# A change to a kernel

A Trainium2 kernel in raw Bass for eight cores. Each change is traced through the code before it is run; then its result is given, and at the end why.

## The inputs

From the reference program:

~~~python
kernel_name = 'mk_seq_postln_d1_jaxref_1024_5a8452'
~~~

The reference program's inputs, by name, type and shape, before any split over the cores:

~~~text
L0_attn_x: float32 [8, 4096, 1024]
L0_attn_Wq: float32 [1024, 1024]
L0_attn_Wk: float32 [1024, 1024]
L0_attn_Wv: float32 [1024, 2048]
L0_attn_Wg: float32 [1024, 2048]
L0_attn_gk_w1: float32 [1024, 16]
L0_attn_gk_w2: float32 [16, 1024]
L0_attn_gk_b2: float32 [1024]
L0_attn_g_norm_w: float32 [512]
L0_attn_Wo: float32 [2048, 1024]
L0_ffn_W_r: float32 [1024, 1024]
L0_ffn_W_k: float32 [1024, 1024]
L0_ffn_W_v: float32 [1024, 1024]
L0_ffn_mu_r: float32 [1024]
L0_ffn_mu_k: float32 [1024]
~~~

## The kernel

This version passes the check below. Parts that the changes do not touch are left out, as marked.

~~~python
import numpy as np
from contextlib import ExitStack
import concourse.bass as bass
import concourse.mybir as mybir
from concourse.bass_utils import run_bass_kernel_spmd
F32 = mybir.dt.float32
BF16 = mybir.dt.bfloat16
AF = mybir.ActivationFunctionType
ALU = mybir.AluOpType
L = 4096
D = 1024
T = 256
NT = L // T
EPS = 1e-5
LN16 = np.float32(np.log(16.0))
S116 = np.float32(1.0 / 16.0)
INV_D = float(1.0 / D)
def build_program():
    nc = bass.Bass("TRN2", target_bir_lowering=False)
    dt = nc.dram_tensor
    x_d = dt("x", [L, D], F32, kind="ExternalInput")
    xt_d = dt("xt", [NT, 128, 2048], F32, kind="ExternalInput")
    wv_d = dt("wv", [4, 128, 4096], F32, kind="ExternalInput")
    wg_d = dt("wg", [4, 128, 4096], F32, kind="ExternalInput")
# ... lines 25 to 44 left out
    with ExitStack() as ES:
        def sem(name):
            return ES.enter_context(nc.semaphore(name))
        def sems(name, n):
            return [sem(f"{name}{k}") for k in range(n)]
        ident = ES.enter_context(nc.sbuf_tensor("ident_s", [128, 128], BF16))
        gnw = ES.enter_context(nc.sbuf_tensor("gnw_s", [128, 4], F32))
        mur = ES.enter_context(nc.sbuf_tensor("mur_s", [128, 8], F32))
        muk = ES.enter_context(nc.sbuf_tensor("muk_s", [128, 8], F32))
        mhalf = ES.enter_context(nc.sbuf_tensor("mhalf", [128, 2], F32))
        with ExitStack() as P1:
            def sb(name, cols, dt_, rows=128):
                return P1.enter_context(nc.sbuf_tensor(name, [rows, cols], dt_))
            WV = sb("WV", 16384, BF16)
            WQ = sb("WQ", 8192, BF16)
            WK = sb("WK", 8192, BF16)
            WG = sb("WG", 16384, BF16)
            XT = [sb("XT0", 2048, BF16), sb("XT1", 2048, BF16)]
            F1 = sb("F1", 2048, F32)
            F2 = sb("F2", 2048, F32)
            SM = sb("SM", 2048, BF16)
            KS = sb("KS", 2048, BF16)
            S = sb("S", 4096, F32)
            V, SG = [None, None], [None, None]
            V[0], SG[0] = sb("V0", 4096, BF16), sb("SG0", 4096, BF16)
            QT = sb("QT", 2048, BF16)
            KT = sb("KT", 2048, BF16)
            PM = sb("PM", 1536, BF16)
            V[1], SG[1] = sb("V1", 4096, BF16), sb("SG1", 4096, BF16)
            SB = sb("SB", 4096, BF16)
            WS = sb("WS", 1024, F32)
            WSB = sb("WSB", 1024, BF16)
            SQJ = sb("SQJ", 1024, BF16)
# ... lines 78 to 82 left out
            EAC = [sb("EAC0", 8, F32), sb("EAC1", 8, F32), sb("EAC2", 8, F32)]
            ssq = sb("ssq", 8, F32)
            rln = sb("rln", 8, F32)
            rms = sb("rms", 8, F32)
        with ExitStack() as P2:
            def sb2(name, cols, dt_):
                return P2.enter_context(nc.sbuf_tensor(name, [128, cols], dt_))
            WO = sb2("WO", 16384, BF16)
# ... lines 91 to 93 left out
            OT = [sb2("OT0", 4096, BF16), sb2("OT1", 4096, BF16)]
            XB = [sb2("XB0", 2048, F32), sb2("XB1", 2048, F32)]
            U = [sb2("U0", 2048, F32), sb2("U1", 2048, F32), sb2("U2", 2048, F32)]
            SJ = sb2("SJ", 2048, BF16)
            ln1 = sb2("ln1", 16, F32)
            ln2 = sb2("ln2", 16, F32)
            YB = sb2("YB", 2048, BF16)
            YT = [sb2("YT0", 8 * 272, BF16), sb2("YT1", 8 * 272, BF16)]
            DY = sb2("DY", 2048, BF16)
            XR = sb2("XR", 2048, BF16)
            XK = sb2("XK", 2048, BF16)
            KA = sb2("KA", 2048, BF16)
            RK = sb2("RK", 1024, F32)
            SI = sb2("SI", 2048, F32)
            W = [sb2("W0", 2048, F32), sb2("W1", 2048, F32)]
        PX = [ES.enter_context(nc.psum_tensor(f"PX{k}", [128, 1024], F32)) for k in range(2)]
        PY = [ES.enter_context(nc.psum_tensor(f"PY{k}", [128, 1024], F32)) for k in range(2)]
        PR = [PY[0], PY[1], PX[0], PX[1]]
        s_cst, s_c2, s_gw = sem("s_cst"), sem("s_c2"), sem("s_gw")
        s_wv, s_wg, s_wq, s_wk = sems("s_wv", 4), sems("s_wg", 4), sems("s_wq", 2), sems("s_wk", 2)
        s_xt = sems("s_xt", 2)
        s_init = sem("s_init")
        s_wsl, s_wsm, s_wss, s_wcv = sem("s_wsl"), sem("s_wsm"), sem("s_wss"), sem("s_wcv")
        s_z1, s_z, s_vp, s_gp, s_qp, s_kp = sem("s_z1"), sem("s_z"), sem("s_vp"), sem("s_gp"), sem("s_qp"), sem("s_kp")
        s_a, s_o, s_kt, s_st = sem("s_a"), sem("s_o"), sem("s_kt"), sem("s_st")
        s_z1b, s_ez, s_ln, s_cum, s_em, s_eac, s_ep = (
            sem("s_z1b"), sem("s_ez"), sem("s_ln"), sem("s_cum"), sem("s_em"), sem("s_eac"), sem("s_ep"))
        s_va, s_vd, s_sg, s_qe, s_ke = sem("s_va"), sem("s_vd"), sem("s_sg"), sem("s_qe"), sem("s_ke")
        s_sta, s_mid = sem("s_sta"), sem("s_mid")
        s_pm, s_sq, s_rl, s_rr, s_og, s_ktc, s_su, s_sb = (
            sem("s_pm"), sem("s_sq"), sem("s_rl"), sem("s_rr"), sem("s_og"), sem("s_ktc"), sem("s_su"), sem("s_sb"))
        s_kst = sems("s_kst", 2)
# ... lines 126 to 134 left out
        def wait(E, s, v):
            if v > 0:
                E.wait_ge(s, v)
        YSLOT = {}
        for j in range(NT + 1):
            if j == 0:
                names = ["gk", "Z0", "Z1"]
            elif j == 1:
                names = ["gk", "Z0", "Z1", "kt0", "kt1", "st0", "st1", "st2", "st3", "A0", "A1", "o0", "o1", "o2", "o3"]
            elif j < NT:
                names = ["gk", "A0", "A1", "o0", "o1", "st0", "st1", "o2", "st2", "st3", "o3"]
            else:
                names = ["A0", "A1", "o0", "o1", "o2", "o3"]
            for nm in names:
                YSLOT[(j, nm)] = len(YSLOT) % 2
        def py(j, nm):
            return PY[YSLOT[(j, nm)]]
        def tensor_program(E):
            def tok_major(ps, w, xt, tb, half):
                for ng in range(2):
                    blk = half * 2 + ng
                    for kc in range(8):
                        mm = E.matmul(ps[:, ng * 512:(ng + 1) * 512],
                                      xt[:, kc * 256 + tb * 128:kc * 256 + tb * 128 + 128],
                                      w[:, blk * 4096 + kc * 512:blk * 4096 + kc * 512 + 512],
                                      start=(kc == 0), stop=(kc == 7))
                return mm
            def block_major(ps, w, xt, blk):
                for tb in range(2):
                    for kc in range(8):
                        mm = E.matmul(ps[:, tb * 512:(tb + 1) * 512],
                                      xt[:, kc * 256 + tb * 128:kc * 256 + tb * 128 + 128],
                                      w[:, blk * 4096 + kc * 512:blk * 4096 + kc * 512 + 512],
                                      start=(kc == 0), stop=(kc == 7))
                return mm
            def key_major(ps, w, sw, xt, half, first):
                if first:
                    E.wait_ge(sw[half], 16)
                for m4 in range(4):
                    for kc in range(8):
                        mm = E.matmul(ps[:, m4 * 256:(m4 + 1) * 256],
                                      w[:, half * 4096 + kc * 512 + m4 * 128:half * 4096 + kc * 512 + m4 * 128 + 128],
                                      xt[:, kc * 256:(kc + 1) * 256], start=(kc == 0), stop=(kc == 7))
                return mm
            def scores(j, s, hp):
                ps = py(j, f"A{hp}")
                whole = s in (0, NT - 1)
                E.wait_ge(s_qe, 2 * s + hp + 1)
                E.wait_ge(s_ke, 2 * s + hp + 1)
                for h2 in range(2):
                    for kc2 in range(2):
                        c = (hp * 4 + h2 * 2 + kc2) * 256
                        n = 256 if whole else 128
                        E.matmul(ps[:, h2 * 512 + 128:h2 * 512 + 128 + n], KT[:, c:c + 128], QT[:, c:c + n],
                                 start=(kc2 == 0), stop=(kc2 == 1))
                    for kc2 in range(2):
                        c = (hp * 4 + h2 * 2 + kc2) * 256
                        mm = E.matmul(ps[:, h2 * 512:h2 * 512 + 128], KT[:, c + 128:c + 256],
                                      QT[:, c + 128:c + 256], start=False, stop=(kc2 == 1),
                                      skip_group_check=True)
                mm.then_inc(s_a, 1)
            def chunk_out(j, s, h):
                ps = py(j, f"o{h}")
                E.wait_ge(s_pm, 2 * s + h // 2 + 1)
                if s > 0:
                    E.wait_ge(s_sb, 4 * (s - 1) + h + 1)
                v = V[s % 2]
                for tb in range(2):
                    if s > 0:
                        for kc2 in range(2):
                            c = 2 * h + kc2
                            E.matmul(ps[:, tb * 512:(tb + 1) * 512], QT[:, c * 256 + tb * 128:c * 256 + tb * 128 + 128],
                                     SB[:, c * 512:(c + 1) * 512], start=(kc2 == 0), stop=False)
                    for sk in range(tb + 1):
                        bi = (1, 2, 0)[tb + sk]
                        mm = E.matmul(ps[:, tb * 512:(tb + 1) * 512],
                                      PM[:, h * 384 + bi * 128:h * 384 + (bi + 1) * 128],
                                      v[:, sk * 2048 + h * 512:sk * 2048 + (h + 1) * 512],
                                      start=(s == 0 and sk == 0), stop=(sk == tb))
                mm.then_inc(s_o, 1)
            def half_out(j, s, u):
# ... lines 216 to 223 left out
                for h2 in range(2):
# ... lines 225 to 230 left out
                    mm = E.matmul(ps[:, h2 * 512:(h2 + 1) * 512],
                                  PM[:, h * 384 + (1 - tb) * 128:h * 384 + (1 - tb) * 128 + 128],
                                  v[:, tb * 2048 + h * 512:tb * 2048 + (h + 1) * 512], start=False, stop=True)
                mm.then_inc(s_o, 1)
            def key_transposes(hp):
                ps = py(1, f"kt{hp}")
                E.wait_ge(s_ke, hp + 1)
                for c4 in range(4):
                    for sk in range(2):
                        c = (hp * 4 + c4) * 256 + sk * 128
                        mm = E.matmul(ps[:, c4 * 256 + sk * 128:c4 * 256 + sk * 128 + 128], KT[:, c:c + 128],
                                      ident[:, :], start=True, stop=True)
                mm.then_inc(s_kt, 1)
            def first_state(h):
                ps = py(1, f"st{h}")
                E.wait_ge(s_ktc, h // 2 + 1)
                for kc2 in range(2):
                    for sk in range(2):
                        mm = E.matmul(ps[:, kc2 * 512:(kc2 + 1) * 512],
                                      KS[:, (2 * h + kc2) * 256 + sk * 128:(2 * h + kc2) * 256 + sk * 128 + 128],
                                      V[0][:, sk * 2048 + h * 512:sk * 2048 + (h + 1) * 512],
                                      start=(sk == 0), stop=(sk == 1))
                mm.then_inc(s_st, 1)
# ... lines 254 to 265 left out
            def low_rank(j):
                xt = XT[j % 2]
                E.wait_ge(s_xt[j % 2], 16 * (j // 2 + 1))
                for kc in range(8):
                    g = 32 * (kc % 4)
                    mm = E.matmul(py(j, "gk")[g:g + 32, 0:256], gw1[:, kc * 32:(kc + 1) * 32],
                                  xt[:, kc * 256:(kc + 1) * 256], start=(kc < 4), stop=(kc >= 4))
                mm.then_inc(s_z1, 1)
            def gate_logits(ps, half):
                for m4 in range(4):
                    m = half * 4 + m4
                    mm = E.matmul(ps[:, m4 * 256:(m4 + 1) * 256], gw2[:, m * 128:(m + 1) * 128],
                                  z1b[:, :], start=True, stop=True)
                mm.then_inc(s_z, 1)
            def v_unit(j, n):
                return tok_major(PX[n % 2], WV, XT[j % 2], n % 2, n // 2).then_inc(s_vp, 1)
            def g_unit(j, n):
                return tok_major(PX[n % 2], WG, XT[j % 2], n % 2, n // 2).then_inc(s_gp, 1)
            def q_unit(j, half):
                key_major(PX[half], WQ, s_wq, XT[j % 2], half, j == 0).then_inc(s_qp, 1)
            def k_unit(j, half):
                key_major(PX[half], WK, s_wk, XT[j % 2], half, j == 0).then_inc(s_kp, 1)
            def v_block(t, b):
                if b > 0:
                    E.wait_ge((s_vd, s_va)[t], b)
                block_major(PX[t], WV, XT[t], b).then_inc(s_vp, 1)
            def g_block(t, b):
                block_major(PX[t], WG, XT[t], b).then_inc(s_gp, 1)
            E.wait_ge(s_xt[0], 16)
            E.wait_ge(s_wv[0], 16)
            v_block(0, 0)
            E.wait_ge(s_xt[1], 16)
            v_block(1, 0)
            E.wait_ge(s_gw, 32)
            E.wait_ge(s_init, 2)
            low_rank(0)
            E.wait_ge(s_wv[1], 16)
            v_block(0, 1)
            E.wait_ge(s_z1b, 1)
            gate_logits(py(0, "Z0"), 0)
            gate_logits(py(0, "Z1"), 1)
            v_block(1, 1)
            E.wait_ge(s_wv[2], 16)
            v_block(0, 2)
            v_block(1, 2)
            E.wait_ge(s_wv[3], 16)
            v_block(0, 3)
            v_block(1, 3)
            for b in range(4):
                E.wait_ge(s_wg[b], 16)
                if b == 0:
                    E.wait_ge(s_vd, 4)
                else:
                    E.wait_ge(s_sg, 2 * b - 1)
                g_block(0, b)
                if b == 0:
                    E.wait_ge(s_va, 4)
                else:
                    E.wait_ge(s_sg, 2 * b)
                g_block(1, b)
            E.wait_ge(s_sg, 7)
            k_unit(0, 0)
            E.wait_ge(s_sg, 8)
            k_unit(0, 1)
            E.wait_ge(s_ez, 1)
            low_rank(1)
            E.wait_ge(s_z1b, 2)
            E.wait_ge(s_ez, 2)
            gate_logits(py(1, "Z0"), 0)
            gate_logits(py(1, "Z1"), 1)
            E.wait_ge(s_cst, 32)
            E.wait_ge(s_ez, 3)
            key_transposes(0)
            E.wait_ge(s_ez, 4)
            key_transposes(1)
            E.wait_ge(s_ke, 1)
            q_unit(0, 0)
            first_state(0)
            E.wait_ge(s_ktc, 2)
            first_state(1)
            E.wait_ge(s_ke, 2)
            q_unit(0, 1)
            E.wait_ge(s_su, 2)
            first_state(2)
            E.wait_ge(s_su, 4)
            first_state(3)
            E.wait_ge(s_qe, 1)
            k_unit(1, 0)
            E.wait_ge(s_su, 6)
            scores(1, 0, 0)
            E.wait_ge(s_su, 8)
            scores(1, 0, 1)
            E.wait_ge(s_qe, 2)
            k_unit(1, 1)
            chunk_out(1, 0, 0)
            E.wait_ge(s_pm, 2)
            chunk_out(1, 0, 1)
            E.wait_ge(s_ke, 3)
            q_unit(1, 0)
            E.wait_ge(s_og, 2)
            chunk_out(1, 0, 2)
            E.wait_ge(s_og, 4)
            chunk_out(1, 0, 3)
            E.wait_ge(s_ke, 4)
            q_unit(1, 1)
            for j in range(2, NT):
                s = j - 1
                if j == 2:
                    E.wait_ge(s_og, 6)
                else:
                    E.wait_ge(s_su, 8 * s)
                low_rank(j)
                E.wait_ge(s_og, 8 * s)
                scores(j, s, 0)
                if j == 2:
                    E.wait_ge(s_qe, 3)
                else:
                    E.wait_ge(s_ke, 2 * j - 1)
                v_unit(j, 0)
                E.wait_ge(s_z1b, j + 1)
                if j == 2:
                    E.wait_ge(s_qe, 4)
                else:
                    E.wait_ge(s_ke, 2 * j)
                gate_logits(PX[1], 0)
                scores(j, s, 1)
# ... lines 392 to 530 left out
        def scalar_program(E):
# ... lines 532 to 535 left out
            def v_block_copy(b):
                E.wait_ge(s_vp, 2 * b + 2)
                E.copy(V[1][:, :].rearrange("p (a c) -> p a c", a=2)[:, :, b * 512:(b + 1) * 512],
                       PX[1][:, :].rearrange("p (a c) -> p a c", a=2)).then_inc(s_va, 1)
            def norm(j, s, h):
                ps = py(j, f"o{h}")
                E.wait_ge(s_o, 4 * s + h + 1)
                for tb in range(2):
                    wait(E, s_sq, 8 * s + 2 * h + tb - 1)
                    E.activation(SQJ[:, tb * 512:(tb + 1) * 512], ps[:, tb * 512:(tb + 1) * 512], AF.Square,
                                 accum_out=ssq[:, 2 * h + tb:2 * h + tb + 1]).then_inc(s_sq, 1)
                E.wait_ge(s_sq, 8 * s + 2 * h + 2)
                E.activation(rln[:, 2 * h:2 * h + 2], ssq[:, 2 * h:2 * h + 2], AF.Ln,
                             scale=np.float32(1.0 / 512.0), bias=np.float32(EPS)).then_inc(s_rl, 1)
                E.wait_ge(s_rl, 4 * s + h + 1)
                E.activation(rms[:, 2 * h:2 * h + 2], rln[:, 2 * h:2 * h + 2], AF.Exp,
                             scale=np.float32(-0.5)).then_inc(s_rr, 1)
            def k_copy(hp):
                E.wait_ge(s_kt, hp + 1)
                E.copy(KS[:, hp * 1024:(hp + 1) * 1024], py(1, f"kt{hp}")[:, :]).then_inc(s_ktc, 1)
            def low_rank_copy(j):
                E.wait_ge(s_z1, j + 1)
                wait(E, s_z, 2 * j)
                E.activation(z1b[:, :], py(j, "gk")[:, 0:256], AF.Identity, bias=zb[:, 0:1]).then_inc(s_z1b, 1)
            def logits_exp(j, ps, half):
                wait(E, s_ke, 2 * j)
                E.wait_ge(s_z, 2 * j + half + 1)
                E.activation(F1[:, half * 1024:(half + 1) * 1024], ps[:, :], AF.Exp,
                             scale=np.float32(-1.0)).then_inc(s_ez, 1)
            def logits_ln(j):
                E.wait_ge(s_ez, 2 * j + 2)
                E.activation(F1[:, :], F1[:, :], AF.Ln, bias=np.float32(1.0)).then_inc(s_ln, 1)
            def decay_q(j):
                E.wait_ge(s_cum, j + 1)
                wait(E, s_qe, 2 * j)
                E.activation(F2[:, :], F1[:, :], AF.Exp, scale=-S116, bias=-LN16).then_inc(s_em, 1)
            def decay_k(j):
                wait(E, s_su, 8 * (j - 1))
                E.activation(EAC[j % 3][:, :], F1[:, 255::256], AF.Exp, scale=-S116).then_inc(s_eac, 1)
                E.wait_ge(s_eac, j + 1)
                E.wait_ge(s_em, j + 1)
                E.activation(F1[:, :], F1[:, :], AF.Exp, scale=S116).then_inc(s_ep, 1)
            def gate(j, n):
                E.wait_ge(s_gp, 4 * j + n + 1)
                if n == 0:
                    for u in range(4):
                        E.wait_ge(s_os[j % 2][u], 16 * (j // 2))
                E.activation(SG[j % 2][:, (n % 2) * 2048 + (n // 2) * 1024:(n % 2) * 2048 + (n // 2) * 1024 + 1024],
                             PX[n % 2][:, :], AF.Silu).then_inc(s_sg, 1)
            def gate_block(t, b):
                E.wait_ge(s_gp, 2 * b + t + 1)
                E.activation(SG[t][:, :].rearrange("p (a c) -> p a c", a=2)[:, :, b * 512:(b + 1) * 512],
                             PX[t][:, :].rearrange("p (a c) -> p a c", a=2), AF.Silu).then_inc(s_sg, 1)
            def first_state(h):
                E.wait_ge(s_st, h + 1)
                ps = py(1, f"st{h}")
                for kc2 in range(2):
                    c = 2 * h + kc2
                    ins = E.activation(SB[:, c * 512:(c + 1) * 512], ps[:, kc2 * 512:(kc2 + 1) * 512], AF.Identity,
                                       scale=EAC[0][:, c:c + 1])
                ins.then_inc(s_sb, 1)
                E.copy(S[:, h * 1024:(h + 1) * 1024], ps[:, :]).then_inc(s_su, 2)
            E.wait_ge(s_init, 3)
            v_block_copy(0)
            low_rank_copy(0)
            logits_exp(0, py(0, "Z0"), 0)
            logits_exp(0, py(0, "Z1"), 1)
            logits_ln(0)
            v_block_copy(1)
            v_block_copy(2)
            decay_q(0)
            decay_k(0)
            v_block_copy(3)
            for b in range(4):
                gate_block(0, b)
                gate_block(1, b)
            low_rank_copy(1)
            logits_exp(1, py(1, "Z0"), 0)
            logits_exp(1, py(1, "Z1"), 1)
            k_copy(0)
            k_copy(1)
            logits_ln(1)
            for h in range(4):
                first_state(h)
            decay_q(1)
            decay_k(1)
            for h in range(4):
                norm(1, 0, h)
            for j in range(2, NT):
                s = j - 1
                low_rank_copy(j)
# ... lines 627 to 689 left out
        def vector_program(E):
# ... lines 691 to 701 left out
            def v_block_copy(b):
                E.wait_ge(s_vp, 2 * b + 1)
                E.tensor_copy(V[0][:, :].rearrange("p (a c) -> p a c", a=2)[:, :, b * 512:(b + 1) * 512],
                              PX[0][:, :].rearrange("p (a c) -> p a c", a=2)).then_inc(s_vd, 1)
            def masked(j, s, hp):
                E.wait_ge(s_a, 2 * s + hp + 1)
                n = 384 if s in (0, NT - 1) else 256
                E.tensor_tensor(PM[:, hp * 768:(hp + 1) * 768].rearrange("p (a b) -> p a b", a=2)[:, :, 0:n],
                                py(j, f"A{hp}")[:, :].rearrange("p (a b) -> p a b", a=2)[:, :, 0:n],
                                mask3[:, 0:n].unsqueeze(1).broadcast_to([128, 2, n]),
                                ALU.mult).then_inc(s_pm, 1)
            def gated(j, s, h):
                ps = py(j, f"o{h}")
                E.wait_ge(s_rr, 4 * s + h + 1)
                for tb in range(2):
                    g = SG[s % 2][:, tb * 2048 + h * 512:tb * 2048 + (h + 1) * 512]
                    E.scalar_tensor_tensor(g, ps[:, tb * 512:(tb + 1) * 512], rms[:, 2 * h + tb:2 * h + tb + 1], g,
                                           ALU.mult, ALU.mult).then_inc(s_og, 1)
            def half_gated(j, s, u):
# ... lines 721 to 723 left out
                for h2 in range(2):
                    h = 2 * hp + h2
                    g = SG[s % 2][:, tb * 2048 + h * 512:tb * 2048 + (h + 1) * 512]
                    E.scalar_tensor_tensor(g, ps[:, h2 * 512:(h2 + 1) * 512], rms[:, 2 * u + h2:2 * u + h2 + 1], g,
                                           ALU.mult, ALU.mult).then_inc(s_og, 1)
            def sums(j):
                E.wait_ge(s_ln, j + 1)
                for kc in range(8):
                    ins = E.tensor_tensor_scan(F1[:, kc * 256:(kc + 1) * 256], F1[:, kc * 256:(kc + 1) * 256],
                                               F1[:, kc * 256:(kc + 1) * 256], 0.0, ALU.add, ALU.bypass)
                ins.then_inc(s_cum, 1)
            def mid_state(j, s, h):
                E.wait_ge(s_sta, 4 * (s - 1) + h + 1)
                E.wait_ge(s_o, 4 * s + (0 if h < 2 else 3))
                for kc2 in range(2):
                    c = 2 * h + kc2
                    ins = E.scalar_tensor_tensor(SM[:, (c % 4) * 512:(c % 4 + 1) * 512], S[:, c * 512:(c + 1) * 512],
                                                 EAC[(s - 1) % 3][:, c:c + 1],
                                                 py(j, f"st{h}")[:, kc2 * 512:(kc2 + 1) * 512], ALU.mult, ALU.add)
                ins.then_inc(s_mid, 1)
# ... lines 744 to 759 left out
            def queries(j, half):
                sl = slice(half * 1024, (half + 1) * 1024)
                E.wait_ge(s_em, j + 1)
                E.wait_ge(s_qp, 2 * j + half + 1)
                wait(E, s_o, 4 * (j - 2) + 3 + half if j > 2 else 0)
                E.tensor_tensor(QT[:, sl], PX[half][:, :], F2[:, sl], ALU.mult).then_inc(s_qe, 1)
            def keys(j):
                E.wait_ge(s_ep, j + 1)
                for half in range(2):
                    sl = slice(half * 1024, (half + 1) * 1024)
                    E.wait_ge(s_kp, 2 * j + half + 1)
                    if j == 1:
                        E.wait_ge(s_a, half + 1)
                        E.wait_ge(s_kt, half + 1)
                    elif j > 1:
                        E.wait_ge(s_kst[half], 16 * (j - 1))
                    E.tensor_tensor(KT[:, sl], PX[half][:, :], F1[:, sl], ALU.mult).then_inc(s_ke, 1)
            v_block_copy(0)
            v_block_copy(1)
            sums(0)
            v_block_copy(2)
            v_block_copy(3)
            keys(0)
            queries(0, 0)
            sums(1)
            queries(0, 1)
            E.wait_ge(s_cst, 32)
            masked(1, 0, 0)
            masked(1, 0, 1)
            keys(1)
            gated(1, 0, 0)
            gated(1, 0, 1)
            queries(1, 0)
            gated(1, 0, 2)
            gated(1, 0, 3)
            queries(1, 1)
            E.wait_ge(s_su, 8)
            for j in range(2, NT):
                s = j - 1
                masked(j, s, 0)
# ... lines 800 to 913 left out
        def gpsimd_program(E):
            def load_xt(j):
                E.dma_start(out=XT[j % 2][:, :], in_=xt_d[j, :, :]).then_inc(s_xt[j % 2], 16)
            def load_v(b):
                E.dma_start(out=WV[:, b * 4096:(b + 1) * 4096], in_=wv_d[b, :, :]).then_inc(s_wv[b], 16)
            load_xt(0)
            load_v(0)
            load_xt(1)
            E.dma_start(out=gw1[:, :], in_=gw1_d[:, :]).then_inc(s_gw, 16)
            E.dma_start(out=gw2[:, :], in_=gw2_d[:, :]).then_inc(s_gw, 16)
            load_v(1)
            load_v(2)
            load_v(3)
            for b in range(4):
                E.dma_start(out=WG[:, b * 4096:(b + 1) * 4096], in_=wg_d[b, :, :]).then_inc(s_wg[b], 16)
            for b in range(2):
                E.dma_start(out=WK[:, b * 4096:(b + 1) * 4096], in_=wk_d[b, :, :]).then_inc(s_wk[b], 16)
            E.dma_start(out=mask3[:, :], in_=mask_d[:, :]).then_inc(s_cst, 16)
            E.dma_start(out=ident[:, :], in_=ident_d[:, :]).then_inc(s_cst, 16)
            for b in range(2):
                E.dma_start(out=WQ[:, b * 4096:(b + 1) * 4096], in_=wq_d[b, :, :]).then_inc(s_wq[b], 16)
            E.wait_ge(s_qp, 2)
            load_xt(2)
            E.wait_ge(s_c2, 64)
            for j in range(NT):
                if 1 < j < NT - 1:
                    E.wait_ge(s_kp, 2 * j)
                    E.wait_ge(s_qp, 2 * j)
                    load_xt(j + 1)
                E.wait_ge(s_wsl, 16 * (j + 1))
                wait(E, s_wss, 16 * j)
# ... lines 945 to 974 left out
        def sync_program(E):
# ... lines 976 to 987 left out
                E.dma_start(out=o_d[s * T + tb * 128:s * T + tb * 128 + 128, hp * 1024:(hp + 1) * 1024],
                            in_=SG[s % 2][:, tb * 2048 + hp * 1024:tb * 2048 + (hp + 1) * 1024]
                            ).then_inc(s_os[s % 2][u], 16)
            E.wait_ge(s_wq[1], 16)
            for j in range(NT):
                wait(E, s_wsm, j)
                E.dma_start(out=WS[:, :], in_=wo_d[j, :, :]).then_inc(s_wsl, 16)
                if j > 1:
# ... lines 996 to 1067 left out
    def blocks(w, nb):
        n = w.shape[1] // nb
        return np.ascontiguousarray(w.reshape(8, 128, nb, n).transpose(2, 1, 0, 3).reshape(nb, 128, 8 * n))
# ... lines 1071 to 1105 left out
~~~

## The check

Each version is built for the chip and then run in the instruction-level simulator with its race detector on. The run must end, and the outputs must be finite and agree with the reference within bounds. A version can fail by a data race, a semaphore race, a deadlock, NaN or inf, wrong values, a read of memory that it has not written, or a refusal by the build. The simulator fills memory that was never written with NaN and refuses most reads of bytes that still belong to an earlier tile.

## Change 1, to the kernel above

~~~diff
--- before.py
+++ after.py
@@ -106,12 +106,18 @@
             RK = sb2("RK", 1024, F32)
             SI = sb2("SI", 2048, F32)
             W = [sb2("W0", 2048, F32), sb2("W1", 2048, F32)]
+        KT0, QT0 = SM, SB
+        FK = [F1, S[:, 0:2048], F1]
+        FQ = [F2, S[:, 2048:4096], F2]
+        def decays(F, j):
+            return F[j] if j < 2 else F[2]
         PX = [ES.enter_context(nc.psum_tensor(f"PX{k}", [128, 1024], F32)) for k in range(2)]
         PY = [ES.enter_context(nc.psum_tensor(f"PY{k}", [128, 1024], F32)) for k in range(2)]
         PR = [PY[0], PY[1], PX[0], PX[1]]
         s_cst, s_c2, s_gw = sem("s_cst"), sem("s_c2"), sem("s_gw")
         s_wv, s_wg, s_wq, s_wk = sems("s_wv", 4), sems("s_wg", 4), sems("s_wq", 2), sems("s_wk", 2)
         s_xt = sems("s_xt", 2)
+        s_wva, s_wvb = sems("s_wva", 4), sems("s_wvb", 2)
         s_init = sem("s_init")
         s_wsl, s_wsm, s_wss, s_wcv = sem("s_wsl"), sem("s_wsm"), sem("s_wss"), sem("s_wcv")
         s_z1, s_z, s_vp, s_gp, s_qp, s_kp = sem("s_z1"), sem("s_z"), sem("s_vp"), sem("s_gp"), sem("s_qp"), sem("s_kp")
@@ -140,7 +146,7 @@
             if j == 0:
                 names = ["gk", "Z0", "Z1"]
             elif j == 1:
-                names = ["gk", "Z0", "Z1", "kt0", "kt1", "st0", "st1", "st2", "st3", "A0", "A1", "o0", "o1", "o2", "o3"]
+                names = ["gk", "Z0", "Z1", "kt0", "kt1", "A0", "A1", "st0", "o0", "st1", "o1", "st2", "o2", "st3", "o3"]
             elif j < NT:
                 names = ["gk", "A0", "A1", "o0", "o1", "st0", "st1", "o2", "st2", "st3", "o3"]
             else:
@@ -149,6 +155,7 @@
                 YSLOT[(j, nm)] = len(YSLOT) % 2
         def py(j, nm):
             return PY[YSLOT[(j, nm)]]
+        GORDER = [(0, 0), (1, 0), (0, 1), (1, 1), (0, 2), (0, 3), (1, 2), (1, 3)]
         def tensor_program(E):
             def tok_major(ps, w, xt, tb, half):
                 for ng in range(2):
@@ -159,9 +166,9 @@
                                       w[:, blk * 4096 + kc * 512:blk * 4096 + kc * 512 + 512],
                                       start=(kc == 0), stop=(kc == 7))
                 return mm
-            def block_major(ps, w, xt, blk):
-                for tb in range(2):
-                    for kc in range(8):
+            def block_major(ps, w, xt, blk, kcs=range(8)):
+                for tb in range(2):
+                    for kc in kcs:
                         mm = E.matmul(ps[:, tb * 512:(tb + 1) * 512],
                                       xt[:, kc * 256 + tb * 128:kc * 256 + tb * 128 + 128],
                                       w[:, blk * 4096 + kc * 512:blk * 4096 + kc * 512 + 512],
@@ -179,18 +186,19 @@
             def scores(j, s, hp):
                 ps = py(j, f"A{hp}")
                 whole = s in (0, NT - 1)
-                E.wait_ge(s_qe, 2 * s + hp + 1)
-                E.wait_ge(s_ke, 2 * s + hp + 1)
+                kt, qt = (KT0, QT0) if s == 0 else (KT, QT)
+                E.wait_ge(s_qe, 2 * s + hp + 1 if s > 1 else 1 + 2 * hp if s == 0 else 2 + 2 * hp)
+                E.wait_ge(s_ke, 2 * s + hp + 1 if s > 1 else 1 + 2 * hp if s == 0 else 2 + 2 * hp)
                 for h2 in range(2):
                     for kc2 in range(2):
                         c = (hp * 4 + h2 * 2 + kc2) * 256
                         n = 256 if whole else 128
-                        E.matmul(ps[:, h2 * 512 + 128:h2 * 512 + 128 + n], KT[:, c:c + 128], QT[:, c:c + n],
+                        E.matmul(ps[:, h2 * 512 + 128:h2 * 512 + 128 + n], kt[:, c:c + 128], qt[:, c:c + n],
                                  start=(kc2 == 0), stop=(kc2 == 1))
                     for kc2 in range(2):
                         c = (hp * 4 + h2 * 2 + kc2) * 256
-                        mm = E.matmul(ps[:, h2 * 512:h2 * 512 + 128], KT[:, c + 128:c + 256],
-                                      QT[:, c + 128:c + 256], start=False, stop=(kc2 == 1),
+                        mm = E.matmul(ps[:, h2 * 512:h2 * 512 + 128], kt[:, c + 128:c + 256],
+                                      qt[:, c + 128:c + 256], start=False, stop=(kc2 == 1),
                                       skip_group_check=True)
                 mm.then_inc(s_a, 1)
             def chunk_out(j, s, h):
@@ -234,11 +242,11 @@
                 mm.then_inc(s_o, 1)
             def key_transposes(hp):
                 ps = py(1, f"kt{hp}")
-                E.wait_ge(s_ke, hp + 1)
+                E.wait_ge(s_ke, 2 * hp + 1)
                 for c4 in range(4):
                     for sk in range(2):
                         c = (hp * 4 + c4) * 256 + sk * 128
-                        mm = E.matmul(ps[:, c4 * 256 + sk * 128:c4 * 256 + sk * 128 + 128], KT[:, c:c + 128],
+                        mm = E.matmul(ps[:, c4 * 256 + sk * 128:c4 * 256 + sk * 128 + 128], KT0[:, c:c + 128],
                                       ident[:, :], start=True, stop=True)
                 mm.then_inc(s_kt, 1)
             def first_state(h):
@@ -282,109 +290,119 @@
             def g_unit(j, n):
                 return tok_major(PX[n % 2], WG, XT[j % 2], n % 2, n // 2).then_inc(s_gp, 1)
             def q_unit(j, half):
-                key_major(PX[half], WQ, s_wq, XT[j % 2], half, j == 0).then_inc(s_qp, 1)
+                key_major(PX[half if j > 1 else j], WQ, s_wq, XT[j % 2], half, j == 0).then_inc(s_qp, 1)
             def k_unit(j, half):
-                key_major(PX[half], WK, s_wk, XT[j % 2], half, j == 0).then_inc(s_kp, 1)
-            def v_block(t, b):
+                key_major(PX[half if j > 1 else j], WK, s_wk, XT[j % 2], half, j == 0).then_inc(s_kp, 1)
+            def v_block(t, b, kcs=range(8)):
                 if b > 0:
                     E.wait_ge((s_vd, s_va)[t], b)
-                block_major(PX[t], WV, XT[t], b).then_inc(s_vp, 1)
-            def g_block(t, b):
-                block_major(PX[t], WG, XT[t], b).then_inc(s_gp, 1)
+                return block_major(PX[t], WV, XT[t], b, kcs)
+            def g_block(n):
+                t, b = GORDER[n]
+                if t == 0:
+                    E.wait_ge(s_wg[b], 16)
+                if n < 2:
+                    E.wait_ge(s_qe, 3 + n)
+                else:
+                    E.wait_ge(s_sg, n - 1)
+                block_major(PX[n % 2], WG, XT[t], b).then_inc(s_gp, 1)
             E.wait_ge(s_xt[0], 16)
-            E.wait_ge(s_wv[0], 16)
-            v_block(0, 0)
+            for part in range(4):
+                E.wait_ge(s_wva[part], 16)
+                mm = v_block(0, 0, (2 * part, 2 * part + 1))
+            mm.then_inc(s_vp, 1)
             E.wait_ge(s_xt[1], 16)
-            v_block(1, 0)
+            v_block(1, 0).then_inc(s_vp, 1)
             E.wait_ge(s_gw, 32)
             E.wait_ge(s_init, 2)
             low_rank(0)
-            E.wait_ge(s_wv[1], 16)
-            v_block(0, 1)
+            E.wait_ge(s_wvb[0], 16)
+            v_block(0, 1, range(4))
             E.wait_ge(s_z1b, 1)
             gate_logits(py(0, "Z0"), 0)
             gate_logits(py(0, "Z1"), 1)
-            v_block(1, 1)
-            E.wait_ge(s_wv[2], 16)
-            v_block(0, 2)
-            v_block(1, 2)
-            E.wait_ge(s_wv[3], 16)
-            v_block(0, 3)
-            v_block(1, 3)
-            for b in range(4):
-                E.wait_ge(s_wg[b], 16)
-                if b == 0:
-                    E.wait_ge(s_vd, 4)
-                else:
-                    E.wait_ge(s_sg, 2 * b - 1)
-                g_block(0, b)
-                if b == 0:
-                    E.wait_ge(s_va, 4)
-                else:
-                    E.wait_ge(s_sg, 2 * b)
-                g_block(1, b)
-            E.wait_ge(s_sg, 7)
-            k_unit(0, 0)
-            E.wait_ge(s_sg, 8)
-            k_unit(0, 1)
+            E.wait_ge(s_wvb[1], 16)
+            v_block(0, 1, range(4, 8)).then_inc(s_vp, 1)
+            v_block(1, 1).then_inc(s_vp, 1)
             E.wait_ge(s_ez, 1)
             low_rank(1)
+            E.wait_ge(s_wv[2], 16)
+            v_block(0, 2).then_inc(s_vp, 1)
             E.wait_ge(s_z1b, 2)
             E.wait_ge(s_ez, 2)
             gate_logits(py(1, "Z0"), 0)
             gate_logits(py(1, "Z1"), 1)
+            v_block(1, 2).then_inc(s_vp, 1)
+            E.wait_ge(s_wv[3], 16)
+            v_block(0, 3).then_inc(s_vp, 1)
+            v_block(1, 3).then_inc(s_vp, 1)
+            E.wait_ge(s_vd, 4)
+            k_unit(0, 0)
+            E.wait_ge(s_va, 4)
+            k_unit(1, 0)
             E.wait_ge(s_cst, 32)
             E.wait_ge(s_ez, 3)
             key_transposes(0)
+            E.wait_ge(s_ke, 1)
+            k_unit(0, 1)
+            E.wait_ge(s_ke, 2)
+            k_unit(1, 1)
             E.wait_ge(s_ez, 4)
             key_transposes(1)
-            E.wait_ge(s_ke, 1)
             q_unit(0, 0)
+            E.wait_ge(s_ke, 4)
+            q_unit(1, 0)
+            E.wait_ge(s_ktc, 1)
+            scores(1, 0, 0)
+            E.wait_ge(s_qe, 1)
+            q_unit(0, 1)
+            E.wait_ge(s_qe, 2)
+            q_unit(1, 1)
+            E.wait_ge(s_ktc, 2)
+            scores(1, 0, 1)
+            g_block(0)
+            E.wait_ge(s_pm, 1)
             first_state(0)
-            E.wait_ge(s_ktc, 2)
+            g_block(1)
+            E.wait_ge(s_pm, 2)
+            chunk_out(1, 0, 0)
+            E.wait_ge(s_su, 2)
+            E.wait_ge(s_sb, 1)
             first_state(1)
-            E.wait_ge(s_ke, 2)
-            q_unit(0, 1)
-            E.wait_ge(s_su, 2)
+            g_block(2)
+            E.wait_ge(s_og, 2)
+            chunk_out(1, 0, 1)
+            E.wait_ge(s_su, 4)
+            E.wait_ge(s_sb, 2)
             first_state(2)
-            E.wait_ge(s_su, 4)
+            g_block(3)
+            g_block(4)
+            E.wait_ge(s_og, 4)
+            chunk_out(1, 0, 2)
+            E.wait_ge(s_su, 6)
+            E.wait_ge(s_sb, 3)
             first_state(3)
-            E.wait_ge(s_qe, 1)
-            k_unit(1, 0)
-            E.wait_ge(s_su, 6)
-            scores(1, 0, 0)
-            E.wait_ge(s_su, 8)
-            scores(1, 0, 1)
-            E.wait_ge(s_qe, 2)
-            k_unit(1, 1)
-            chunk_out(1, 0, 0)
-            E.wait_ge(s_pm, 2)
-            chunk_out(1, 0, 1)
-            E.wait_ge(s_ke, 3)
-            q_unit(1, 0)
-            E.wait_ge(s_og, 2)
-            chunk_out(1, 0, 2)
-            E.wait_ge(s_og, 4)
+            g_block(5)
+            E.wait_ge(s_og, 6)
             chunk_out(1, 0, 3)
-            E.wait_ge(s_ke, 4)
-            q_unit(1, 1)
+            g_block(6)
+            g_block(7)
             for j in range(2, NT):
                 s = j - 1
+                E.wait_ge(s_su, 8 * s)
                 if j == 2:
-                    E.wait_ge(s_og, 6)
-                else:
-                    E.wait_ge(s_su, 8 * s)
+                    E.wait_ge(s_sb, 4)
                 low_rank(j)
                 E.wait_ge(s_og, 8 * s)
                 scores(j, s, 0)
                 if j == 2:
-                    E.wait_ge(s_qe, 3)
+                    E.wait_ge(s_sg, 7)
                 else:
                     E.wait_ge(s_ke, 2 * j - 1)
                 v_unit(j, 0)
                 E.wait_ge(s_z1b, j + 1)
                 if j == 2:
-                    E.wait_ge(s_qe, 4)
+                    E.wait_ge(s_sg, 8)
                 else:
                     E.wait_ge(s_ke, 2 * j)
                 gate_logits(PX[1], 0)
@@ -537,13 +555,15 @@
                 E.wait_ge(s_vp, 2 * b + 2)
                 E.copy(V[1][:, :].rearrange("p (a c) -> p a c", a=2)[:, :, b * 512:(b + 1) * 512],
                        PX[1][:, :].rearrange("p (a c) -> p a c", a=2)).then_inc(s_va, 1)
-            def norm(j, s, h):
+            def squares(j, s, h):
                 ps = py(j, f"o{h}")
                 E.wait_ge(s_o, 4 * s + h + 1)
                 for tb in range(2):
                     wait(E, s_sq, 8 * s + 2 * h + tb - 1)
                     E.activation(SQJ[:, tb * 512:(tb + 1) * 512], ps[:, tb * 512:(tb + 1) * 512], AF.Square,
                                  accum_out=ssq[:, 2 * h + tb:2 * h + tb + 1]).then_inc(s_sq, 1)
+            def norm(j, s, h):
+                squares(j, s, h)
                 E.wait_ge(s_sq, 8 * s + 2 * h + 2)
                 E.activation(rln[:, 2 * h:2 * h + 2], ssq[:, 2 * h:2 * h + 2], AF.Ln,
                              scale=np.float32(1.0 / 512.0), bias=np.float32(EPS)).then_inc(s_rl, 1)
@@ -558,23 +578,29 @@
                 wait(E, s_z, 2 * j)
                 E.activation(z1b[:, :], py(j, "gk")[:, 0:256], AF.Identity, bias=zb[:, 0:1]).then_inc(s_z1b, 1)
             def logits_exp(j, ps, half):
-                wait(E, s_ke, 2 * j)
+                f = decays(FK, j)
+                if j > 1:
+                    E.wait_ge(s_ke, 2 * j)
                 E.wait_ge(s_z, 2 * j + half + 1)
-                E.activation(F1[:, half * 1024:(half + 1) * 1024], ps[:, :], AF.Exp,
+                E.activation(f[:, half * 1024:(half + 1) * 1024], ps[:, :], AF.Exp,
                              scale=np.float32(-1.0)).then_inc(s_ez, 1)
             def logits_ln(j):
+                f = decays(FK, j)
                 E.wait_ge(s_ez, 2 * j + 2)
-                E.activation(F1[:, :], F1[:, :], AF.Ln, bias=np.float32(1.0)).then_inc(s_ln, 1)
+                E.activation(f[:, 0:2048], f[:, 0:2048], AF.Ln, bias=np.float32(1.0)).then_inc(s_ln, 1)
             def decay_q(j):
                 E.wait_ge(s_cum, j + 1)
-                wait(E, s_qe, 2 * j)
-                E.activation(F2[:, :], F1[:, :], AF.Exp, scale=-S116, bias=-LN16).then_inc(s_em, 1)
+                if j > 1:
+                    E.wait_ge(s_qe, 2 * j)
+                E.activation(decays(FQ, j)[:, 0:2048], decays(FK, j)[:, 0:2048], AF.Exp,
+                             scale=-S116, bias=-LN16).then_inc(s_em, 1)
             def decay_k(j):
+                f = decays(FK, j)
                 wait(E, s_su, 8 * (j - 1))
-                E.activation(EAC[j % 3][:, :], F1[:, 255::256], AF.Exp, scale=-S116).then_inc(s_eac, 1)
+                E.activation(EAC[j % 3][:, :], f[:, 255:2048:256], AF.Exp, scale=-S116).then_inc(s_eac, 1)
                 E.wait_ge(s_eac, j + 1)
                 E.wait_ge(s_em, j + 1)
-                E.activation(F1[:, :], F1[:, :], AF.Exp, scale=S116).then_inc(s_ep, 1)
+                E.activation(f[:, 0:2048], f[:, 0:2048], AF.Exp, scale=S116).then_inc(s_ep, 1)
             def gate(j, n):
                 E.wait_ge(s_gp, 4 * j + n + 1)
                 if n == 0:
@@ -582,10 +608,11 @@
                         E.wait_ge(s_os[j % 2][u], 16 * (j // 2))
                 E.activation(SG[j % 2][:, (n % 2) * 2048 + (n // 2) * 1024:(n % 2) * 2048 + (n // 2) * 1024 + 1024],
                              PX[n % 2][:, :], AF.Silu).then_inc(s_sg, 1)
-            def gate_block(t, b):
-                E.wait_ge(s_gp, 2 * b + t + 1)
+            def gate_block(n):
+                t, b = GORDER[n]
+                E.wait_ge(s_gp, n + 1)
                 E.activation(SG[t][:, :].rearrange("p (a c) -> p a c", a=2)[:, :, b * 512:(b + 1) * 512],
-                             PX[t][:, :].rearrange("p (a c) -> p a c", a=2), AF.Silu).then_inc(s_sg, 1)
+                             PX[n % 2][:, :].rearrange("p (a c) -> p a c", a=2), AF.Silu).then_inc(s_sg, 1)
             def first_state(h):
                 E.wait_ge(s_st, h + 1)
                 ps = py(1, f"st{h}")
@@ -594,7 +621,6 @@
                     ins = E.activation(SB[:, c * 512:(c + 1) * 512], ps[:, kc2 * 512:(kc2 + 1) * 512], AF.Identity,
                                        scale=EAC[0][:, c:c + 1])
                 ins.then_inc(s_sb, 1)
-                E.copy(S[:, h * 1024:(h + 1) * 1024], ps[:, :]).then_inc(s_su, 2)
             E.wait_ge(s_init, 3)
             v_block_copy(0)
             low_rank_copy(0)
@@ -602,25 +628,34 @@
             logits_exp(0, py(0, "Z1"), 1)
             logits_ln(0)
             v_block_copy(1)
+            low_rank_copy(1)
+            logits_exp(1, py(1, "Z0"), 0)
+            logits_exp(1, py(1, "Z1"), 1)
             v_block_copy(2)
+            logits_ln(1)
             decay_q(0)
             decay_k(0)
             v_block_copy(3)
-            for b in range(4):
-                gate_block(0, b)
-                gate_block(1, b)
-            low_rank_copy(1)
-            logits_exp(1, py(1, "Z0"), 0)
-            logits_exp(1, py(1, "Z1"), 1)
+            decay_q(1)
+            decay_k(1)
             k_copy(0)
             k_copy(1)
-            logits_ln(1)
-            for h in range(4):
-                first_state(h)
-            decay_q(1)
-            decay_k(1)
-            for h in range(4):
-                norm(1, 0, h)
+            gate_block(0)
+            first_state(0)
+            gate_block(1)
+            squares(1, 0, 0)
+            first_state(1)
+            gate_block(2)
+            squares(1, 0, 1)
+            first_state(2)
+            gate_block(3)
+            gate_block(4)
+            squares(1, 0, 2)
+            first_state(3)
+            gate_block(5)
+            squares(1, 0, 3)
+            gate_block(6)
+            gate_block(7)
             for j in range(2, NT):
                 s = j - 1
                 low_rank_copy(j)
@@ -713,6 +748,8 @@
             def gated(j, s, h):
                 ps = py(j, f"o{h}")
                 E.wait_ge(s_rr, 4 * s + h + 1)
+                if s == 0:
+                    E.wait_ge(s_sg, (1, 3, 5, 6)[h])
                 for tb in range(2):
                     g = SG[s % 2][:, tb * 2048 + h * 512:tb * 2048 + (h + 1) * 512]
                     E.scalar_tensor_tensor(g, ps[:, tb * 512:(tb + 1) * 512], rms[:, 2 * h + tb:2 * h + tb + 1], g,
@@ -727,11 +764,19 @@
                     E.scalar_tensor_tensor(g, ps[:, h2 * 512:(h2 + 1) * 512], rms[:, 2 * u + h2:2 * u + h2 + 1], g,
                                            ALU.mult, ALU.mult).then_inc(s_og, 1)
             def sums(j):
+                f = decays(FK, j)
                 E.wait_ge(s_ln, j + 1)
                 for kc in range(8):
-                    ins = E.tensor_tensor_scan(F1[:, kc * 256:(kc + 1) * 256], F1[:, kc * 256:(kc + 1) * 256],
-                                               F1[:, kc * 256:(kc + 1) * 256], 0.0, ALU.add, ALU.bypass)
+                    ins = E.tensor_tensor_scan(f[:, kc * 256:(kc + 1) * 256], f[:, kc * 256:(kc + 1) * 256],
+                                               f[:, kc * 256:(kc + 1) * 256], 0.0, ALU.add, ALU.bypass)
                 ins.then_inc(s_cum, 1)
+            def first_rms(h):
+                E.wait_ge(s_sq, 2 * h + 2)
+                E.tensor_scalar(rln[:, 2 * h:2 * h + 2], ssq[:, 2 * h:2 * h + 2], 1.0 / 512.0, EPS,
+                                ALU.mult, ALU.add).then_inc(s_rl, 1)
+            def first_state(h):
+                E.wait_ge(s_st, h + 1)
+                E.tensor_copy(S[:, h * 1024:(h + 1) * 1024], py(1, f"st{h}")[:, :]).then_inc(s_su, 2)
             def mid_state(j, s, h):
                 E.wait_ge(s_sta, 4 * (s - 1) + h + 1)
                 E.wait_ge(s_o, 4 * s + (0 if h < 2 else 3))
@@ -760,40 +805,48 @@
             def queries(j, half):
                 sl = slice(half * 1024, (half + 1) * 1024)
                 E.wait_ge(s_em, j + 1)
-                E.wait_ge(s_qp, 2 * j + half + 1)
+                E.wait_ge(s_qp, 2 * j + half + 1 if j > 1 else 2 * half + j + 1)
                 wait(E, s_o, 4 * (j - 2) + 3 + half if j > 2 else 0)
-                E.tensor_tensor(QT[:, sl], PX[half][:, :], F2[:, sl], ALU.mult).then_inc(s_qe, 1)
+                E.tensor_tensor((QT if j > 0 else QT0)[:, sl], PX[half if j > 1 else j][:, :],
+                                decays(FQ, j)[:, sl], ALU.mult).then_inc(s_qe, 1)
+            def first_keys(j, half):
+                sl = slice(half * 1024, (half + 1) * 1024)
+                E.wait_ge(s_ep, j + 1)
+                E.wait_ge(s_kp, 2 * half + j + 1)
+                E.tensor_tensor((KT0, KT)[j][:, sl], PX[j][:, :], decays(FK, j)[:, sl], ALU.mult).then_inc(s_ke, 1)
             def keys(j):
                 E.wait_ge(s_ep, j + 1)
                 for half in range(2):
                     sl = slice(half * 1024, (half + 1) * 1024)
                     E.wait_ge(s_kp, 2 * j + half + 1)
-                    if j == 1:
-                        E.wait_ge(s_a, half + 1)
-                        E.wait_ge(s_kt, half + 1)
-                    elif j > 1:
-                        E.wait_ge(s_kst[half], 16 * (j - 1))
+                    E.wait_ge(s_kst[half], 16 * (j - 1))
                     E.tensor_tensor(KT[:, sl], PX[half][:, :], F1[:, sl], ALU.mult).then_inc(s_ke, 1)
             v_block_copy(0)
             v_block_copy(1)
             sums(0)
             v_block_copy(2)
+            sums(1)
             v_block_copy(3)
-            keys(0)
-            queries(0, 0)
-            sums(1)
-            queries(0, 1)
+            for half in range(2):
+                first_keys(0, half)
+                first_keys(1, half)
             E.wait_ge(s_cst, 32)
-            masked(1, 0, 0)
-            masked(1, 0, 1)
-            keys(1)
+            for half in range(2):
+                queries(0, half)
+                queries(1, half)
+                masked(1, 0, half)
+            first_state(0)
+            first_rms(0)
+            first_state(1)
             gated(1, 0, 0)
+            first_rms(1)
+            first_state(2)
             gated(1, 0, 1)
-            queries(1, 0)
+            first_rms(2)
+            first_state(3)
             gated(1, 0, 2)
+            first_rms(3)
             gated(1, 0, 3)
-            queries(1, 1)
-            E.wait_ge(s_su, 8)
             for j in range(2, NT):
                 s = j - 1
                 masked(j, s, 0)
@@ -917,28 +970,39 @@
             def load_v(b):
                 E.dma_start(out=WV[:, b * 4096:(b + 1) * 4096], in_=wv_d[b, :, :]).then_inc(s_wv[b], 16)
             load_xt(0)
-            load_v(0)
+            for part in range(4):
+                E.dma_start(out=WV[:, part * 1024:(part + 1) * 1024],
+                            in_=wv_d[0, :, part * 1024:(part + 1) * 1024]).then_inc(s_wva[part], 16)
             load_xt(1)
             E.dma_start(out=gw1[:, :], in_=gw1_d[:, :]).then_inc(s_gw, 16)
             E.dma_start(out=gw2[:, :], in_=gw2_d[:, :]).then_inc(s_gw, 16)
-            load_v(1)
+            for part in range(2):
+                E.dma_start(out=WV[:, 4096 + part * 2048:4096 + (part + 1) * 2048],
+                            in_=wv_d[1, :, part * 2048:(part + 1) * 2048]).then_inc(s_wvb[part], 16)
             load_v(2)
             load_v(3)
-            for b in range(4):
-                E.dma_start(out=WG[:, b * 4096:(b + 1) * 4096], in_=wg_d[b, :, :]).then_inc(s_wg[b], 16)
             for b in range(2):
                 E.dma_start(out=WK[:, b * 4096:(b + 1) * 4096], in_=wk_d[b, :, :]).then_inc(s_wk[b], 16)
             E.dma_start(out=mask3[:, :], in_=mask_d[:, :]).then_inc(s_cst, 16)
             E.dma_start(out=ident[:, :], in_=ident_d[:, :]).then_inc(s_cst, 16)
             for b in range(2):
                 E.dma_start(out=WQ[:, b * 4096:(b + 1) * 4096], in_=wq_d[b, :, :]).then_inc(s_wq[b], 16)
-            E.wait_ge(s_qp, 2)
+            for b in range(4):
+                E.dma_start(out=WG[:, b * 4096:(b + 1) * 4096], in_=wg_d[b, :, :]).then_inc(s_wg[b], 16)
+            def first_power(h):
+                E.wait_ge(s_rl, h + 1)
+                E.tensor_tensor(rms[:, 2 * h:2 * h + 2], rln[:, 2 * h:2 * h + 2], mhalf[:, :], ALU.pow).then_inc(s_rr, 1)
+            E.wait_ge(s_init, 3)
+            for h in range(3):
+                first_power(h)
+            E.wait_ge(s_gp, 6)
             load_xt(2)
+            first_power(3)
             E.wait_ge(s_c2, 64)
             for j in range(NT):
                 if 1 < j < NT - 1:
                     E.wait_ge(s_kp, 2 * j)
-                    E.wait_ge(s_qp, 2 * j)
+                    E.wait_ge(s_gp, 4 * j)
                     load_xt(j + 1)
                 E.wait_ge(s_wsl, 16 * (j + 1))
                 wait(E, s_wss, 16 * j)
@@ -988,7 +1052,7 @@
                 E.dma_start(out=o_d[s * T + tb * 128:s * T + tb * 128 + 128, hp * 1024:(hp + 1) * 1024],
                             in_=SG[s % 2][:, tb * 2048 + hp * 1024:tb * 2048 + (hp + 1) * 1024]
                             ).then_inc(s_os[s % 2][u], 16)
-            E.wait_ge(s_wq[1], 16)
+            E.wait_ge(s_wg[3], 16)
             for j in range(NT):
                 wait(E, s_wsm, j)
                 E.dma_start(out=WS[:, :], in_=wo_d[j, :, :]).then_inc(s_wsl, 16)
~~~

### Trace

1. The hunks, in order.
- Names: KT0=SM, QT0=SB. Chunk 1's decay tables move into S: FK[1]=S[:,0:2048], FQ[1]=S[:,2048:4096]. Semaphores s_wva (4) and s_wvb (2) are new.
- YSLOT for j=1 is reordered, with the same 15 names. GORDER is new.
- Tensor helpers: block_major takes kcs. scores, key_transposes, q_unit, k_unit, v_block and g_block get new operands, banks and counts. The prologue is reordered.
- Scalar: norm is split into squares plus the rest. The decays use f. The copy to S leaves, and the order changes.
- Vector: first_rms, first_state and first_keys are added, with s_sg waits in gated and a new order. `E.wait_ge(s_su, 8)` goes.
- GpSimd: split WV loads, WG last, first_power, and s_gp guards on load_xt. Sync waits s_wg[3].

2. PY slots. Indices 0–2 are j=0: gk 0, Z0 1, Z1 0. Then j=1 is gk 1, Z0 0, Z1 1, kt0 0, kt1 1, A0 0, A1 1, every st on PY0 and every o on PY1. Eighteen names in total put j=2's gk on 0 and A0 on 1, as before. Each reuse from low_rank(1) to A0 of j=2 and its guard:
- low_rank(1) on PY1: s_ez 1. Z0(1): s_ez 2. Z1(1): s_z1b 2.
- kt0: s_ez 3. kt1: s_ez 4. A0: s_ktc 1. A1: s_ktc 2.
- st0: s_pm 1. o0: s_pm 2. st1, st2, st3: s_su 2/4/6 and s_sb 1/2/3.
- o1, o2, o3: s_og 2/4/6. low_rank(2): s_su 8 and s_sb 4. A0 of j=2: s_og 8.

Both readers of each st tile are covered.

3. PX slots. V copies free PX0 at s_vd 4 and PX1 at s_va 4, before k_unit(0,0) and k_unit(1,0). k_unit(0,1) waits s_ke 1 and k_unit(1,1) waits s_ke 2. Does q_unit(0,0) overwrite PX0 before first_keys(0,1)? That is the third s_ke increment, and key_transposes(1) ahead of it waits `2 * hp + 1` = 3. q_unit(1,0) waits 4; the second halves wait s_qe 1 and 2. g_block(0) and (1) wait s_qe 3 and 4. Later g_block(n) waits s_sg n-1, the gate of n-2 in the same PX. At j=2, s_sg 7 and 8 free PX0 and PX1.

4. Counts. s_kp and s_ke go (0,0),(1,0),(0,1),(1,1) as 1..4, and so do s_qp and s_qe. first_keys and queries wait 2*half+j+1, which matches. scores at s=0 waits 1 and 3; s=1 waits 2 and 4; s=2 waits 5 and 6. The conditional expression parses that way.

5. Partial weights. Each s_wva part is 1024 columns, kc 2p and 2p+1; each s_wvb part is 2048, kc 0–3 and 4–7. tb0 and tb1 are separate 2 KiB banks, and start is at kc 0 only. gate_logits runs between the halves of v_block(0,1), but on PY, so no first_mm clears PX bits. v_block(0,1) waits s_vd 1 twice, harmlessly, and returns mm for one s_vp increment.

6. KT0 in SM. Readers are key_transposes and scores at s=0. mid_state(2,1,·) overwrites SM only after s_sta and `E.wait_ge(s_o, 4 * s + ...)` = 4 or more, later in PE order than those scores. That closes it.

7. QT0 in SB. Scalar first_state(0) writes SB[0:1024] after s_st 1, behind scores(1,0,0). first_state(1) writes SB[1024:2048] after s_st 2, behind scores(1,0,1) and s_pm 2. chunk_out at s=0 reads neither SB nor QT.

8. Chunk 1 tables in S. Could vector first_state overwrite a live table? PE waited s_ke 4 before any st, and g_block(1) waits s_qe 4 ahead of st1. The first copy writes S[0:1024], FK[1], whose readers ended at s_ke 4. FQ[1] starts at 2048, overwritten only by h=2 and 3. decay_k(1)'s writes precede s_ep 2, which first_keys(1,·) needs. F1 at j=2 waits s_ke 4 and F2 waits s_qe 4. Slices such as `f[:, 255:2048:256]` give eight elements.

9. The removed vector s_su 8. mid_state reads S written by the vector engine itself, and the Trainium skill warns that a same-engine read after write needs a semaphore. PE's low_rank(2) waits s_su 8, and mid_state waits s_sta before reading a PE-written state tile. The body that increments s_sta is left out, so this rests on PE order.

10. Deadlock, run by hand.
- Early scalar: v copy 1 needs s_vp 4, low_rank_copy(1) z1 2, logits s_z 4, v copy 2 s_vp 6. Vector reaches v copy 2 after sums(0), giving s_vd 3 for v_block(0,3).
- Middle: PE st0, g1, o0, st1 (su 2, sb 1), g2, then o1 needs og 2. gated 0 needs first_state(1) from st1, sg 1 and s_rr 1. s_rr 1 follows squares 0 → first_rms(0) → first_power(0), all issued earlier. o2 repeats this with og 4.
- Last: gpsimd waits s_gp 6 before first_power(3). g5 is ahead of o3 on PE and needs sg 4 and s_wg[3]. gated 3 needs sg 6, which is gate 5, ahead of squares 3.

No cycle appears.

11. Gating. gated h needs SG[0] block h: GORDER places (0,h) at n=0,2,4,5, so s_sg 1,3,5,6 is exact. SG[1] gates end before s_sg 8, which PE awaits at j=2 ahead of scores(j,s,1).

12. XT reuse. load_xt(2) replaces XT[0]; its last reader is n=5, gp 6. load_xt(3) waits s_gp 8. For later j the s_qp wait is gone. v_unit(j,0) waiting s_ke 2j-1 shows k is the last user of PX0 in an iteration, so s_kp 2j covers earlier PE reads. The middle of that loop is left out.

13. New arithmetic. first_rms gives ssq/512+EPS; pow with mhalf on GpSimd is all SBUF. mhalf's writer is left out; the added `E.wait_ge(s_init, 3)` stands in front. The vector copy from PSUM is one input, fp32.

14. Is the split read of st{h} a fault? Scalar Identity and vector tensor_copy both wait only s_st h+1, so they may read one bank together. The Trainium skill's PSUM page says read against read in one bank × quadrant collides on silicon. Neither access writes, so no byte depends on their order; the check is a simulator with a race detector. Whether that detector counts two reads is not shown, so this stays an open risk.

15. Weighing. Every write is ordered by a printed line, apart from the places marked left out, and the waits are satisfiable. The riskiest new memory reuse is S as chunk 1's table, closed by s_ke 4 and s_qe 4. The remaining threat is the unordered pair of reads of st{h}, a possible bank conflict. The forecast is a pass, with a bank conflict as the likeliest alternative.

Verdict before the run: it passes the check (chance of passing: 66 in 100).

### Result

The version failed with a data race.

~~~text
PsumBankConflict: PSUM bank conflict (core 0): DVE READ(PY0) and the earlier Activation READ(PY0) both use PSUM bank 4, partitions 0-31, and nothing orders them: the earlier instruction is Activation instruction #22 and engine DVE is only synchronized with Activation instructions through #20.
Prior Instruction I-11678 : ACT Activation out=[dt.bfloat16@SB_set:[[4096, 128], [1, 512]]] in=[dt.float32@PY0_set:[[1024, 128], [1, 512]], 0, dt.float32@EAC0_set:[[8, 128], [1, 1]], 0] func=ActivationFunctionType.Identity 
Current Instruction I-9301 : DVE TensorCopy out=[dt.float32@S_set:[[4096, 128], [1, 1024]]] in=[dt.float32@PY0_set:[[1024, 128], [1, 1024]]]  update:S[s_su]+=2
~~~

## Trying a fix

Step 14 found this: the DVE `tensor_copy` and the Activation `Identity` both read `py(1, f"st{h}")` in PY0, bank 4, behind only `s_st`. DVE is synchronized through Activation #20, while the reader is #22. The copy has to wait for `s_sb`, raised after both Identity reads.

~~~diff
--- before.py
+++ after.py
@@ -777,4 +777,5 @@
             def first_state(h):
                 E.wait_ge(s_st, h + 1)
+                E.wait_ge(s_sb, h + 1)
                 E.tensor_copy(S[:, h * 1024:(h + 1) * 1024], py(1, f"st{h}")[:, :]).then_inc(s_su, 2)
             def mid_state(j, s, h):
~~~

Each `first_state(h)` on the scalar engine raises `s_sb` once, so count h+1 orders both PY0 banks before the copy. The new risk is a deadlock. Scalar `first_state(h)` needs squares h-1, whose output tile needs at most `gated` h-2, and vector issues that before copy h. No cycle follows. Nothing is allocated. A fault hidden in the left-out middle loop or its changed guards remains the main threat. Chance of passing: 83 in 100.

The patched version passed the check.

The run confirms that `E.wait_ge(s_sb, h + 1)` removes the PY0 conflict and brings no deadlock; the patched version was not run on a chip. It cures the fault. The kept `s_st` wait is redundant, because scalar waits for the same count before raising `s_sb`. Given up is any overlap of the copy with the second Identity read, even on different banks. The split evacuation stays.

## Why change 1 failed

The deciding rule is from the Trainium skill's PSUM page: two engines must not use one bank and quadrant together, reads included. Before the change `E.copy(S[:, h * 1024:(h + 1) * 1024], ps[:, :])` followed both activations in scalar's FIFO queue. On a chip, where the reads overlap in time, that page measured the collision error and mostly wrong data; this kernel was not run on one.

The trace in hindsight. Step 14 found the pair but discounted it: "Neither access writes, so no byte depends on their order". That does not make the pair harmless. The PSUM page cited in the same step says colliding readers mostly get wrong data, so the contents of S and SB are at stake. The step then left open whether the checker counts two reads; the run shows that it does.

Step 2's "Both readers of each st tile are covered" holds only against PE's next overwrite, through `s_su` and `s_sb`; nothing there ordered the readers with each other. Step 13 checked the new vector copy for operand legality alone. Step 15 counted ordered writes where ordered accesses were needed, and treated a missing order visible in the printed code as a mere threat.

The PX, count and gating recounts in steps 3, 4 and 11 hold.

To carry over. When one of several accesses to a PSUM bank and quadrant moves to another engine, look for a semaphore wait, direct or through a chain, that orders it with the others, since the queue order that separated them is lost and even two unordered reads by different engines conflict.
